# A change to a kernel

A Trainium2 kernel in Tile. Each change is traced through the code before it is run; then its result is given, and at the end why.

## The inputs

From the reference program:

~~~python
kernel_name = 'mk_perceiver_d2_seqx_r4_6a7776'
~~~

The reference program's inputs, by name, type and shape:

~~~text
x: float32 [16, 64, 256]
ctx_1024: float32 [16, 1024, 256]
L0_xattn_Wq: float32 [256, 16, 64]
L0_xattn_bq: float32 [16, 64]
L0_xattn_Wk: float32 [256, 16, 64]
L0_xattn_bk: float32 [16, 64]
L0_xattn_Wv: float32 [256, 16, 64]
L0_xattn_bv: float32 [16, 64]
L0_xattn_Wo: float32 [16, 64, 256]
L0_xattn_bo: float32 [256]
L0_attn_wq: float32 [256, 64]
L0_attn_bq: float32 [64]
L0_attn_wqc: float32 [64, 128]
L0_attn_bqc: float32 [128]
L0_attn_wqr: float32 [256, 128]
L0_attn_bqr: float32 [128]
L0_attn_wkv: float32 [256, 64]
L0_attn_bkv: float32 [64]
L0_attn_wkr: float32 [256, 128]
L0_attn_bkr: float32 [128]
L0_attn_wkc: float32 [64, 128]
L0_attn_bkc: float32 [128]
L0_attn_wv: float32 [64, 256]
L0_attn_bv: float32 [256]
L0_attn_wo: float32 [256, 256]
L0_attn_bo: float32 [256]
L0_ffn_theta: float32 [256, 256]
L0_ffn_phi: float32 [256, 256]
L0_ffn_theta_noise: float32 [256, 256]
L0_ffn_phi_noise: float32 [256, 256]
L1_xattn_gamma_x: float32 [256]
L1_xattn_beta_x: float32 [256]
L1_xattn_gamma_l: float32 [256]
L1_xattn_beta_l: float32 [256]
L1_xattn_Wq: float32 [256, 512]
L1_xattn_Wkv: float32 [256, 1024]
L1_xattn_Wo: float32 [512, 256]
L1_attn_Wq: float32 [256, 1024]
L1_attn_Wk: float32 [256, 1024]
L1_attn_Wv: float32 [256, 1024]
L1_attn_Wpost: float32 [1024, 256]
L1_ffn_Wr: float32 [256, 8]
L1_ffn_W1: float32 [8, 256, 1024]
L1_ffn_W2: float32 [8, 1024, 256]
~~~

## The kernel

This version passes the check below. Parts that the changes do not touch are left out, as marked.

~~~python
from contextlib import ExitStack
import concourse.bass as bass
import concourse.tile as tile
from concourse import mybir
from concourse.masks import make_identity
from concourse._compat import with_exitstack
F32 = mybir.dt.float32
AF = mybir.ActivationFunctionType
ALU = mybir.AluOpType
AX = mybir.AxisListType
P = 128
B, M, D = 16, 64, 256
NTOK = B * M
NT = NTOK // P
NC = D // P
N = 1024
# ... lines 17 to 19 left out
TWO_PI = 6.283185307179586
ROUND = 12582912.0
C_XBQ, C_XBV = 0, 8
C_BQ, C_BKV, C_BQC, C_BKC, C_BQR, C_BQRS, C_BKR, C_BKRS = range(16, 24)
C_GL, C_BL, C_GX, C_BX = 24, 26, 28, 30
C_XBK = 32
NCOL = 48
R_XBO, R_BV, R_BO = 0, 256, 512
NROW = 768
R_XBK, R_XBQ = 0, 1024
NROWB = 2048
# ... lines 31 to 38 stand in the diff
    ctx: ExitStack,
    tc: tile.TileContext,
    x: bass.AP,
    context: bass.AP,
    cols_in: bass.AP,
    rows_in: bass.AP,
    rowsb_in: bass.AP,
    k2_in: bass.AP,
    k4_in: bass.AP,
    k6_in: bass.AP,
    k7_in: bass.AP,
    x_wq: bass.AP,
    x_wk: bass.AP,
    x_wv: bass.AP,
    x_wo: bass.AP,
    a_w1: bass.AP,
    a_w2: bass.AP,
    a_wo: bass.AP,
    f_w: bass.AP,
    l_wq: bass.AP,
    l_wkv: bass.AP,
    l_wo: bass.AP,
    s_wq: bass.AP,
    s_wk: bass.AP,
    s_wv: bass.AP,
    s_wo: bass.AP,
    m_wr: bass.AP,
    m_w1: bass.AP,
    m_w2: bass.AP,
    out: bass.AP,
):
    nc = tc.nc
    glob = ctx.enter_context(tc.tile_pool(name="glob", bufs=1))
    small = ctx.enter_context(tc.tile_pool(name="small", bufs=4))
    ps = ctx.enter_context(tc.tile_pool(name="ps", bufs=3, space=bass.MemoryType.PSUM))
    xs = glob.tile([P, NT, D], F32, tag="xs", name="xs")
    ident = glob.tile([P, P], F32, tag="ident", name="ident")
    cols = glob.tile([P, NCOL], F32, tag="cols", name="cols")
    eps = glob.tile([P, 1], F32, tag="eps", name="eps")
    cstat = glob.tile([P, B * NKT, 2], F32, tag="cstat", name="cstat")
    cshift, crstd = cstat[:, :, 0], cstat[:, :, 1]
    def pin(ins):
        return tc.keep_in_program_order(ins)
    in_order = []
    def matmul(*args, **kwargs):
        ins = nc.tensor.matmul(*args, **kwargs)
        return pin(ins) if in_order else ins
# ... lines 86 to 96 stand in the diff
        t = pool.tile([P, w.shape[0] // P, w.shape[1]], F32, tag="w", name=name)
# ... lines 98 to 104 stand in the diff
        mv = pool.tile([P, n, 2], F32, tag="ln_mv", name=f"mv_{key}")
        rstd = pool.tile([P, n], F32, tag="ln_rstd", name=f"rstd_{key}")
        for t in range(n):
            at(nc.vector.bn_stats(st[:, t, :], src[:, t, :]))
            nc.vector.bn_aggr(mv[:, t, :], st[:, t, :])
        inverse_std(rstd, mv[:, :, 1])
        for t in range(n):
            nc.vector.tensor_scalar(
                dst[:, t, :], src[:, t, :], mv[:, t, 0:1], rstd[:, t : t + 1],
                ALU.subtract, ALU.mult,
            )
    def turn_tile(pool, xn, key, gain=None, shift=None):
        hT = pool.tile([P, NC, P], F32, tag="hT", name=f"hT_{key}")
        pt = bank([P, NC, P], f"lnT_{key}")
        for c in range(NC):
            transpose(pt[:, c, :], xn[:, 0, c * P : (c + 1) * P], ident)
        if gain is None:
            nc.vector.tensor_copy(hT, pt)
        else:
            for c in range(NC):
                nc.scalar.activation(
                    hT[:, c, :], pt[:, c, :], AF.Identity,
                    bias=cols[:, shift + c : shift + c + 1],
                    scale=cols[:, gain + c : gain + c + 1],
                )
        return hT
    def project_tile(dst, w, w0, m, hT):
        for c in range(NC):
            matmul(
                dst, lhsT=w[:, c, w0 : w0 + m], rhs=hT[:, c, :],
                start=(c == 0), stop=(c == NC - 1),
            )
    def soft_exp(pool, s, n, key):
        nmax = small.tile([P, 1], F32, tag="nmax", name=f"nmax_{key}")
        nc.vector.tensor_reduce(nmax, s, AX.X, ALU.max, negate=True)
        pr = pool.tile([P, n], F32, tag="pr", name=f"pr_{key}")
        total = small.tile([P, 1], F32, tag="total", name=f"total_{key}")
        nc.scalar.activation(pr, s, AF.Exp, bias=nmax, scale=1.0, accum_out=total)
        return pr, total
    def soft_norm(pr, total, key):
        inv = small.tile([P, 1], F32, tag="inv", name=f"inv_{key}")
        nc.vector.reciprocal(inv, total)
        nc.vector.tensor_scalar(pr, pr, inv, None, ALU.mult)
    wpool = ctx.enter_context(tc.tile_pool(name="wbig", bufs=4))
    mdram = ctx.enter_context(tc.tile_pool(name="m_dram", bufs=1, space=bass.MemoryType.DRAM))
    stc = ExitStack()
    cpool = stc.enter_context(tc.tile_pool(name="ctx", bufs=6))
    stx = ExitStack()
    x_h = stx.enter_context(tc.tile_pool(name="x_h", bufs=1))
    early = ExitStack()
    side = early.enter_context(tc.tile_pool(name="side", bufs=1, side="right"))
    prep = ExitStack()
    sp = prep.enter_context(tc.tile_pool(name="prep", bufs=1, side="right"))
    def load_half(pool, b, h, name, t=None):
        if t is None:
            t = pool.tile([P, 4, D], F32, tag="ctx", name=f"{name}_{b}_{h}")
# ... lines 161 to 168 left out
    nc.sync.dma_start(out=xs[:, 0, :], in_=x3[:, 0, :])
    nc.sync.dma_start(out=cols, in_=cols_in)
    make_identity(nc, ident)
    nc.gpsimd.memset(eps, EPS)
    wq1 = load_weight(wpool, x_wq, "wq1")
    ctx_tiles = {0: load_ctx(0)}
    wkT1 = wpool.tile([P, 8, D], F32, tag="w", name="wkT1")
# ... lines 176 to 178 left out
    nc.sync.dma_start(out=xs[:, 1:, :], in_=x3[:, 1:, :])
# ... lines 180 to 189 left out
    def norm_x(t):
        xn_x[t] = x_h.tile([P, 1, D], F32, tag="xn_x", name=f"xn_x_{t}")
        layer_norm(x_h, xs[:, t : t + 1, :], xn_x[t], f"x_{t}", 1, pin)
    rowsb = sp.tile([P, NROWB], F32, tag="rowsb", name="rowsb")
    nc.gpsimd.dma_start(out=rowsb, in_=rowsb_in.broadcast_to([P, NROWB]))
    fw = sp.tile([P, NC, 4, D], F32, tag="fw", name="fw")
    nc.gpsimd.dma_start(out=fw, in_=f_w.rearrange("(c p) (k n) -> p c k n", p=P, k=4))
    wv1 = load_weight(wpool, x_wv, "wv1")
    wo1 = load_weight(wpool, x_wo, "wo1")
    nc.gpsimd.dma_start(out=rows, in_=rows_in.broadcast_to([P, NROW]))
# ... lines 200 to 203 left out
    def prepare():
        def bias_weights(k):
            prod = sp.tile([P, 1024], F32, tag="prod", name=f"x_prod_{k}")
            bk_row = rowsb[:, R_XBK : R_XBK + 1024]
            other = wq1[:, k, :] if k < NC else rowsb[:, R_XBQ : R_XBQ + 1024]
            dst = wqb[:, k, :] if k < NC else bqk
            pin(nc.gpsimd.tensor_tensor(prod, other, bk_row, ALU.mult))
            pin(nc.vector.tensor_reduce(dst, prod.rearrange("p (h e) -> p h e", e=64), AX.X, ALU.add))
            nc.vector.tensor_scalar(dst, dst, 0.125, None, ALU.mult)
        def forward_weights(c):
            turns = sp.tile([P, 1024], F32, tag="prod", name=f"f_turns_{c}")
            turns = turns[:, 0 : 2 * D].rearrange("p (k n) -> p k n", k=2)
            for k in range(2):
                pin(nc.gpsimd.tensor_tensor(
                    wcs[:, c, k, :], fw[:, c, 2 * k, :], fw[:, c, 2 * k + 1, :], ALU.add
                ))
                nc.gpsimd.tensor_scalar(
                    turns[:, k, :], wcs[:, c, k, :], 1.0 / TWO_PI, 0.25 if k == 0 else 0.0,
                    ALU.mult, ALU.add,
# ... lines 223 to 240 left out
    def small_stages(t):
        v = {}
        def norm(key):
            v["xn"] = a_one.tile([P, 1, D], F32, tag="xn", name=f"xn_{key}_{t}")
            layer_norm(a_one, xs[:, t : t + 1, :], v["xn"], f"{key}_{t}", 1)
        def turn(key):
            v["hT"] = turn_tile(a_one, v["xn"], f"{key}_{t}")
        def project():
            hT = v["hT"]
# ... lines 250 to 277 left out
        def second():
# ... lines 279 to 302 left out
            v["oT"] = a_one.tile([P, 2, P], F32, tag="oT", name=f"a_oT_{t}")
# ... lines 304 to 315 left out
            pr = a_two.tile([P, 8, 64], F32, tag="pr", name=f"a_pr_{t}_{g}")
# ... lines 317 to 328 left out
        def self_turn(g):
            pr = v.pop(("pr", g))
            pt = bank([P, 4, P], f"a_pt_{t}_{g}")
# ... lines 332 to 335 left out
            v["pT", g] = a_one.tile([P, 4, P], F32, tag="pT", name=f"a_pT_{t}_{g}")
            nc.scalar.copy(v["pT", g], pt)
        def self_attend(g):
            pT = v.pop(("pT", g))
            po = bank([P, P], f"a_po_{t}_{g}")
# ... lines 341 to 385 left out
    st = ExitStack()
    two = st.enter_context(tc.tile_pool(name="x_two", bufs=2))
    qkp = st.enter_context(tc.tile_pool(name="x_qk", bufs=3))
    one = st.enter_context(tc.tile_pool(name="x_one", bufs=1))
    ps_s = st.enter_context(tc.tile_pool(name="x_ps_s", bufs=2, space=bass.MemoryType.PSUM))
    ps_o = st.enter_context(tc.tile_pool(name="x_ps_o", bufs=1, space=bass.MemoryType.PSUM))
    NPAIR = 8
    NSTEP = B * NPAIR
    PER_TILE = 2 * NPAIR
    ctxT, qT, qk, kb, pT, acc, pct, oT, probs, blocks = ({} for _ in range(10))
    def queries(t, g):
        if g == 0:
            qT[t] = one.tile([P, NPAIR, P], F32, tag="qT", name=f"x_qT_{t}")
        pq = bank([P, 4, P], f"x_pq_{t}_{g}")
# ... lines 400 to 447 left out
    def first_context(g):
# ... lines 449 to 451 left out
        src = ctx_tiles[0][h]
        pt = bank([P, 4, P], f"ctxT_0_{g}")
# ... lines 454 to 457 left out
    def turn_context(b, h):
# ... lines 459 to 462 left out
        src = ctx_tiles[b][h].rearrange("p k (c j s) -> p k c j s", c=NC, s=32)
# ... lines 464 to 478 left out
    def scores(s):
# ... lines 480 to 490 left out
        nmax = small.tile([P, 1], F32, tag="nmax", name=f"nmax_x_{s}")
        nc.vector.tensor_reduce(nmax, sc, AX.X, ALU.max, negate=True)
        add = kb[t][:, u, i : i + 1]
        shift = small.tile([P, 1], F32, tag="shift", name=f"shift_x_{s}")
        nc.vector.scalar_tensor_tensor(shift, nmax, add, add, ALU.subtract, ALU.add)
        pr = two.tile([P, N], F32, tag="pr", name=f"pr_x_{s}")
        total = small.tile([P, 1], F32, tag="total", name=f"total_x_{s}")
        nc.scalar.activation(pr, sc, AF.Exp, bias=shift, scale=1.0, accum_out=total)
        probs[s] = pr, total
    def turn_probs(s):
        pr, total = probs.pop(s)
# ... lines 502 to 507 left out
            pT[w] = two.tile([P, 4, 2, NKT, 32], F32, tag="pT", name=f"x_pT_{w}")
# ... lines 509 to 550 left out
    def output(t):
        po = bank([P, D], f"x_out_{t}")
        for i in range(NPAIR):
            matmul(
                po, lhsT=oT[t][:, i, :], rhs=wo1[:, i, :],
# ... lines 556 to 587 left out
    pieces = prepare()
    for s in range(NSTEP):
        b, i = divmod(s, NPAIR)
        t, at = divmod(s, PER_TILE)
# ... lines 592 to 627 left out
        if t and at in (2, 3):
            values(t - 1, at - 2)
        if t and at == 4:
            output(t - 1)
            assert not pieces
            if t == 1:
                prep.close()
                a_one = early.enter_context(tc.tile_pool(name="a_one", bufs=1, side="right"))
                a_two = early.enter_context(tc.tile_pool(name="a_two", bufs=2, side="right"))
            pieces = small_stages(t - 1)
# ... lines 638 to 655 left out
    pieces = small_stages(NT - 1)
    st.close()
    stx.close()
    with ExitStack() as st:
        one = st.enter_context(tc.tile_pool(name="l_one", bufs=1))
        two = st.enter_context(tc.tile_pool(name="l_two", bufs=2))
        prp = st.enter_context(tc.tile_pool(name="l_pr", bufs=2))
        kp = st.enter_context(tc.tile_pool(name="l_k", bufs=1))
        ps_s = st.enter_context(tc.tile_pool(name="l_ps_s", bufs=2, space=bass.MemoryType.PSUM))
        ps_o = st.enter_context(tc.tile_pool(name="l_ps_o", bufs=1, space=bass.MemoryType.PSUM))
        NPAIR = 4
        NSTEP = B * NPAIR
# ... lines 668 to 681 left out
        cnT, kT, qT, vlat, pT, pct, oT, probs, blocks = ({} for _ in range(9))
        xn, hT = {}, {}
# ... lines 684 to 688 left out
        def normalise(qq):
# ... lines 690 to 692 left out
            for k in (2 * g, 2 * g + 1):
                at = 4 * hh + k
                nc.scalar.activation(
                    raw[hh][:, k, :], raw[hh][:, k, :], AF.Identity,
                    bias=cshift[:, at : at + 1], scale=crstd[:, at : at + 1],
                )
        def turn_context(qq):
# ... lines 700 to 704 left out
            pt = bank([P, NC, 2, P], f"l_pt_{qq}")
# ... lines 706 to 710 left out
            for c in range(NC):
                nc.scalar.activation(
                    cnT[hh][:, c, g * 256 : (g + 1) * 256],
                    pt[:, c].rearrange("p k t -> p (k t)"), AF.Identity,
                    scale=cols[:, C_GX + c : C_GX + c + 1],
# ... lines 716 to 728 left out
        def keys(kk, j):
# ... lines 730 to 737 left out
            for i in (2 * g + j,):
                slot = key_slots.pop(0)
# ... lines 740 to 756 left out
            for i in (2 * g, 2 * g + 1):
                kr2, slot = kT[b, i, n]
# ... lines 759 to 763 left out
            mv_l[t] = two.tile([P, 2], F32, tag="ln_mv", name=f"mv_l_{t}")
            nc.vector.bn_stats(st6, xs[:, t, :])
            nc.vector.bn_aggr(mv_l[t], st6)
        def latents(t):
# ... lines 768 to 771 left out
            xn[t] = one.tile([P, 1, D], F32, tag="xn", name=f"l_xn_{t}")
# ... lines 773 to 775 left out
        def turn_latents(t):
            pt = bank([P, NC, P], f"lnT_l_{t}")
            for c in range(NC):
                transpose(pt[:, c, :], xn[t][:, 0, c * P : (c + 1) * P], ident)
            hT[t] = one.tile([P, 2, NC, P], F32, tag="hT", name=f"hT_l_{t}")
            for k in range(2):
                for c in range(NC):
                    nc.scalar.activation(
                        hT[t][:, k, c, :], pt[:, c, :], AF.Identity,
                        bias=cols[:, C_BL + c : C_BL + c + 1] if k == 0 else blx[:, c : c + 1],
                        scale=cols[:, C_GL + c : C_GL + c + 1],
# ... lines 787 to 789 left out
        def queries(t):
            qT[t] = two.tile([P, NPAIR, P], F32, tag="qT", name=f"l_qT_{t}")
            for w, key in ((wq4, "pq"), (wkv4, "pkl")):
                pq = bank([P, NPAIR, P], f"l_{key}_{t}")
# ... lines 794 to 816 left out
        def scores(w):
# ... lines 818 to 827 left out
            for n in range(2):
                for j in range(2):
                    k, slot = kT.pop((b, 2 * g + j, n))
# ... lines 831 to 839 left out
            total = small.tile([P, 4], F32, tag="total4", name=f"total_l_{w}")
            prl = two.tile([P, 2, M], F32, tag="prl", name=f"prl_l_{w}")
            probs[w] = sc, sl, nmaxl, [], prl, total
        def soften(w, h):
            sc, sl, nmaxl, pr, prl, total = probs[w]
            nmax = small.tile([P, 1], F32, tag="nmax2", name=f"nmax_l_{w}_{h}")
            nc.vector.tensor_reduce(nmax, sc[h], AX.X, ALU.max, negate=True)
            nc.vector.tensor_tensor(nmax, nmax, nmaxl[:, h : h + 1], ALU.min)
            pr.append(prp.tile([P, N], F32, tag="pr", name=f"pr_l_{w}_{h}"))
            nc.scalar.activation(
                pr[h], sc[h], AF.Exp, bias=nmax, scale=1.0, accum_out=total[:, 2 * h : 2 * h + 1]
            )
            nc.scalar.activation(
                prl[:, h, :], sl[:, h, :], AF.Exp, bias=nmax, scale=1.0,
                accum_out=total[:, 2 * h + 1 : 2 * h + 2],
            )
        def turn_probs(s):
# ... lines 857 to 859 left out
            sc, sl, nmaxl, pr, prl, total = probs[w]
            inv = total[:, 2 * h : 2 * h + 1]
            nc.vector.tensor_tensor(inv, inv, total[:, 2 * h + 1 : 2 * h + 2], ALU.add)
            nc.vector.reciprocal(inv, inv)
            if h == 0:
                blocks[w] = one.tile([P, 4, 2, NKT, 32], F32, tag="blocks", name=f"l_pb_{w}")
            nc.vector.tensor_scalar(pr[h], pr[h], inv, None, ALU.mult)
            nc.vector.tensor_scalar(prl[:, h, :], prl[:, h, :], inv, None, ALU.mult)
# ... lines 868 to 871 left out
            if h == 1:
                pT[w] = two.tile([P, 4, 2, NKT, 32], F32, tag="pT", name=f"l_pT_{w}")
                pb = blocks.pop(w)
# ... lines 875 to 879 left out
        def turn_latent_probs(w):
            b, g = divmod(w, 2)
            t, u = divmod(b, 2)
            prl = probs.pop(w)[4]
            pt = bank([P, 2, M], f"l_ptl_{w}")
            transpose(
                pt.rearrange("p j q -> p (j q)"), prl.rearrange("p h k -> p (h k)"), ident
            )
            for e in range(2):
                copy(
                    e,
                    plat[64 * u : 64 * u + 64, :, u * M : (u + 1) * M].rearrange(
                        "p (i h) q -> p i h q", h=2
                    )[:, 2 * g : 2 * g + 2, e, :],
                    pt[64 * e : 64 * e + 64],
                )
        sums = ps_o.tile([P, NC, 4, M], F32, tag="o", name="l_po")
        def gather(w, c, k):
            b, g = divmod(w, 2)
            t, u = divmod(b, 2)
            f = slice(c * P, (c + 1) * P)
# ... lines 901 to 905 left out
            if c == NC - 1 and k == NKT - 1:
                if w % 4 == 0:
                    pct[t] = one.tile([P, NC, 8, P], F32, tag="pct", name=f"l_pct_{t}")
                gain = cols[:, C_GX : C_GX + NC].unsqueeze(2)
                nc.vector.tensor_tensor(
                    pct[t][:, :, 4 * g : 4 * g + 4, u * M : (u + 1) * M], sums,
                    gain.unsqueeze(3).broadcast_to([P, NC, 4, M]), ALU.mult,
                )
                del pT[w]
        def values(t):
            oT[t] = one.tile([P, NPAIR, P], F32, tag="oT", name=f"l_oT_{t}")
            pv = bank([P, NPAIR, P], f"l_pv_{t}")
            for i in range(NPAIR):
                for c in range(NC + 1):
                    for h in range(2):
                        e0 = i * P + 64 * h
                        slot = 4 * (i // 2) + 2 * h + i % 2
                        matmul(
                            pv[64 * h : 64 * h + 64, i, :],
                            lhsT=wkv4[:, c, 512 + e0 : 576 + e0] if c < NC
                            else vlat[t][:, e0 : e0 + 64],
                            rhs=pct[t][:, c, slot, :] if c < NC else plat[:, 2 * i + h, :],
                            start=(c == 0), stop=(c == NC),
                        )
            nc.vector.tensor_tensor(
                oT[t], pv, bkv[:, 4:8].unsqueeze(2).broadcast_to([P, NPAIR, P]), ALU.add
            )
        def output(t):
            po = bank([P, D], f"l_out_{t}")
            for i in range(NPAIR):
                matmul(
                    po, lhsT=oT[t][:, i, :], rhs=wo4[:, i, :],
                    start=(i == 0), stop=(i == NPAIR - 1),
                )
            nc.vector.tensor_tensor(xs[:, t, :], po, xs[:, t, :], ALU.add)
        NE = m_w1.shape[0]
        routes = ExitStack()
        rt = {}
        rx = {}
        def open_routes():
# ... lines 946 to 1040 stand in the diff
                selves[t] = make_self_pieces(t, sw["pool"])
            return selves[t]
        def make_self_pieces(t, pool):
            NPAIR = 8
            v = {}
            def tile_of(shape, tag, name):
                return pool.tile(shape, F32, tag=tag, name=f"s_{name}_{t}")
            def norm():
                v["xn"] = tile_of([P, 1, D], "xn", "xn")
# ... lines 1050 to 1055 stand in the diff
                pq = bank([P, 4, P], f"s_p{key}_{t}_{g}")
                for j in range(4):
# ... lines 1058 to 1064 stand in the diff
                if j == 0:
                    v["v"] = tile_of([P, 1024], "v", "v")
                pv = bank([P, 512], f"s_pv_{t}_{j}")
                for c in range(NC):
                    matmul(
                        pv, lhsT=v["hT"][:, c, :], rhs=sw["v"][:, c, j * 512 : (j + 1) * 512],
                        start=(c == 0), stop=(c == NC - 1),
                    )
                copy(1 - j, v["v"][:, j * 512 : (j + 1) * 512], pv)
            def self_scores():
                sc = sw["ps"].tile([P, 2, 4, 2, M], F32, tag="s", name=f"s_s_{t}")
                for g in range(4):
                    for u in range(2):
                        at = slice(u * M, (u + 1) * M)
                        for j in range(2):
                            for h in range(2):
                                r = slice(64 * h, 64 * h + 64)
                                matmul(
                                    sc[64 * j : 64 * j + 64, h, g, u, :],
                                    lhsT=v["q"][r, 2 * g + j, at], rhs=v["k"][r, 2 * g + j, at],
                                    start=True, stop=True,
                                )
                for h in range(2):
                    s3 = sc[:, h].rearrange("p g u k -> p (g u) k")
                    mx = small.tile([P, 8], F32, tag="mx", name=f"s_mx_{t}_{h}")
                    nc.vector.tensor_reduce(mx, s3, AX.X, ALU.max)
                    if h == 0:
                        both = tile_of([P, 2, 8, M], "kT", "pr")
                    pr = v["pr", h] = both[:, h]
# ... lines 1094 to 1100 stand in the diff
                    nc.gpsimd.tensor_tensor(
                        pr, pr, sm.unsqueeze(2).broadcast_to([P, 8, M]), ALU.mult
                    )
            def self_turn(h):
                if h == 0:
                    v["pT"] = tile_of([P, 2, 4, P], "qT", "pT")
                pt = bank([P, 4, P], f"s_pt_{t}_{h}")
                for g in range(4):
                    transpose(
                        pt[:, g, :], v["pr", h][:, 2 * g : 2 * g + 2, :].rearrange("p u k -> p (u k)"),
                        ident,
                    )
                copy(h, v["pT"][:, h], pt)
            def self_attend():
                po = sw["ps"].tile([P, 2, NPAIR, M], F32, tag="s", name=f"s_po_{t}")
                for i in range(NPAIR):
                    for h in range(2):
                        for u in range(2):
                            r = slice(64 * u, 64 * u + 64)
                            e0 = (2 * i + h) * M
                            matmul(
                                po[64 * h : 64 * h + 64, u, i, :], lhsT=v["v"][r, e0 : e0 + M],
                                rhs=v["pT"][r, h, i // 2, (i % 2) * M : (i % 2) * M + M],
                                start=True, stop=True,
# ... lines 1125 to 1131 stand in the diff
                    matmul(
# ... lines 1133 to 1140 stand in the diff
                lambda: heads("q", 1), lambda: heads("k", 1),
                lambda: self_values(0), lambda: self_values(1),
                self_scores,
                lambda: self_turn(0), lambda: self_turn(1),
                self_attend, self_output,
            ]
        def issue_one():
            if pieces:
                pieces.pop(0)()
        fetch(3)
        latent_stats(0)
# ... lines 1152 to 1167 left out
        def weave(items, fill):
            done = 0
            for n, item in enumerate(items):
                item()
                upto = len(fill) * (n + 1) // len(items)
# ... lines 1173 to 1189 left out
        for s in range(NSTEP):
# ... lines 1191 to 1193 left out
            elif s + 1 < NSTEP:
                scores((s + 1) // 2)
            turn_probs(s)
            if s + 1 < NSTEP:
                soften((s + 1) // 2, (s + 1) % 2)
            normalise(s + 7)
            items = [lambda j=j: keys(s + 5, j) for j in range(2)]
            items.append(lambda: turn_context(s + 7))
            own = self_steps(s)
            if own and at in (0, 2):
                items.insert(1, own.pop(0))
            if pieces:
                items.append(issue_one)
            if t and at == 2:
                items.append(lambda: values(t - 1))
            if s % 2 == 0 and s:
                items.append(lambda: turn_latent_probs(s // 2 - 1))
            if t and at == 3:
                items.append(lambda: output(t - 1))
            items += own
            if at == 3:
                items.append(lambda: latent_values(t))
            if t + 1 < NT:
                if at == 2:
                    latent_stats(t + 1)
                elif at == 3:
                    latents(t + 1)
                elif at == 4:
                    items.append(lambda: turn_latents(t + 1))
                elif at == 5:
                    items.append(lambda: queries(t + 1))
            if t >= 2 and at == 4:
                items.append(lambda: route_norm(t - 2))
            w = (s - 2) // 2
            fill = [lambda k=k: gather(w, s % 2, k) for k in range(NKT)] if s >= 2 else []
# ... lines 1229 to 1243 stand in the diff
    NF = FF // P
    CAP = NTOK // NE
    assert CAP == P
    def load_expert(e, pool):
        ws = []
        for k, w in enumerate((m_w1[e], m_w2[e])):
            ws.append(pool.tile([P, w.shape[0] // P, w.shape[1]], F32, tag="w", name=f"w{k + 1}_{e}"))
            nc.sync.dma_start(out=ws[k], in_=w.rearrange("(c p) n -> p c n", p=P))
        return ws
# ... lines 1253 to 1306 stand in the diff
            w1 = experts[e][0]
            h[e] = two.tile([P, NF, P], F32, tag="h", name=f"m_h_{e}")
            for g in range(NF // 4):
                ph = bank([P, 4, P], f"m_ph_{e}_{g}")
                for k in range(4):
                    f0 = (4 * g + k) * P
                    for c in range(NC):
                        matmul(
                            ph[:, k, :], lhsT=w1[:, c, f0 : f0 + P], rhs=xe[e][:, c, :],
# ... lines 1316 to 1327 stand in the diff
                matmul(
                    py, lhsT=h[e][:, f, :], rhs=w2[:, f, :], start=(f == 0), stop=(f == NF - 1)
                )
            res = two.tile([P, D], F32, tag="res", name=f"m_res_{e}")
# ... lines 1332 to 1343 stand in the diff
    def rope(length, dim):
        inv = f(1.0) / f(10000.0) ** (np.arange(0, dim, 2, dtype=f) / f(dim))
        freqs = np.arange(length, dtype=f)[:, None] * inv[None, :]
        emb = np.concatenate([freqs, freqs], axis=-1)
        sign = np.where(np.arange(dim) < dim // 2, f(-1.0), f(1.0))
        return np.cos(emb).astype(f), (np.sin(emb) * sign).astype(f)
    row, feat = np.arange(P), np.arange(D)
    k2 = np.zeros((P, NK2), f)
    cos, sin = rope(M, P)
    k2[:, K2_COS : K2_COS + 64] = cos.T
    k2[:, K2_SIN : K2_SIN + 64] = sin.T
    k2[:, K2_CAUSAL : K2_CAUSAL + 64] = np.where(
        np.arange(M)[None, :] <= row[:, None] % M, f(0.0), f(MASKED)
    )
    k2[:, K2_HEAD : K2_HEAD + 8] = row[:, None] // 16 == np.arange(8)[None, :]
    k2[:, K2_HALF : K2_HALF + D] = (feat[None, :] // 16) % 2 == row[:, None] // 64
    k4 = np.concatenate([np.concatenate([a.T, a.T], axis=0) for a in rope(N, 64)], axis=1)
    k6 = np.zeros((P, NK6), f)
    k6[:, K6_TRI : K6_TRI + P] = row[:, None] < row[None, :]
    k6[:, K6_ONES : K6_ONES + P] = 1.0
# ... lines 1364 to 1371 stand in the diff
        v = np.reshape(v, (-1,))
        return v.reshape(n, -1).T
    def tall(v):
        c = np.zeros((P, 1), np.float32)
        c[: v.size, 0] = v
        return c
    def swapped(w):
        return np.concatenate([w[..., P // 2 :], w[..., : P // 2]], axis=-1)
    bk = np.zeros((P, 8, 2), np.float32)
    for h in range(2):
        bk[64 * h : 64 * h + 64, :, h] = a["L0_xattn_bk"].reshape(8, 2, 64)[:, h, :].T
    cols = np.concatenate(
# ... lines 1384 to 1400 left out
        axis=1,
    )
    rows = np.concatenate(
# ... lines 1404 to 1409 left out
    rowsb = np.concatenate(
        [np.reshape(a["L0_xattn_bk"], (-1,)), np.reshape(a["L0_xattn_bq"], (-1,))]
    )[None, :]
    k2, k4, k6, k7 = _constants(np)
    wqr, wkr = a["L0_attn_wqr"], a["L0_attn_wkr"]
    return [
        ("x", a["x"].reshape(NTOK, D)),
# ... lines 1417 to 1422 left out
        ("k6", k6),
        ("k7", k7),
# ... lines 1425 to 1428 left out
        (
            "a_w1",
            np.concatenate(
                [a["L0_attn_wq"], a["L0_attn_wkv"], wqr, swapped(wqr), wkr, swapped(wkr)], axis=1
            ),
        ),
        ("a_w2", np.concatenate([a["L0_attn_wqc"], a["L0_attn_wkc"], a["L0_attn_wv"]], axis=1)),
        ("a_wo", a["L0_attn_wo"]),
        (
            "f_w",
            np.concatenate(
# ... lines 1440 to 1445 left out
                axis=1,
# ... lines 1447 to 1451 left out
        ("s_wq", a["L1_attn_Wq"]),
        ("s_wk", a["L1_attn_Wk"]),
        ("s_wv", a["L1_attn_Wv"]),
        ("s_wo", a["L1_attn_Wpost"]),
        ("m_wr", a["L1_ffn_Wr"]),
# ... lines 1457 to 1459 left out
def kernel(**inputs):
# ... lines 1461 to 1466 left out
    arrays, args = {}, []
    for name, a in _layout(_np, {k: _np.asarray(v) for k, v in inputs.items()}):
        a = _np.ascontiguousarray(a)
        arrays[f"in_{name}_dram"] = a
        args.append(
            nc.dram_tensor(
                f"in_{name}_dram", a.shape, _mybir.dt.from_np(a.dtype), kind="ExternalInput"
# ... lines 1474 to 1480 left out
~~~

## The check

Each version is built for the chip and then run in the instruction-level simulator with its race detector on. The run must end, and the outputs must be finite and agree with the reference within bounds. A version can fail by a data race, a semaphore race, a deadlock, NaN or inf, wrong values, a read of memory that it has not written, or a refusal by the build. The simulator fills memory that was never written with NaN and refuses most reads of bytes that still belong to an earlier tile. Tile gives a tile its slot at its first write; tiles of one tag take their slots in the order in which the code first writes them, while other ready work may be reordered; a deadlock over slots is found when the kernel is built.

## Change 1, to the kernel above

~~~diff
--- before.py
+++ after.py
@@ -31,8 +31,9 @@
 A_WQ, A_WKV, A_WQR, A_WQRS, A_WKR, A_WKRS = 0, 64, 128, 256, 384, 512
 K2_COS, K2_SIN, K2_CAUSAL, K2_HEAD, K2_HALF = 0, 64, 128, 192, 200
 NK2 = 456
-K6_TRI, K6_ONES, K6_DESC, K6_PLACE, K6_META = 0, 128, 256, 264, 272
-NK6 = 288
+K6_TRI, K6_ONES, K6_DESC, K6_PLACE, K6_META, K6_IOTA = 0, 128, 256, 264, 272, 288
+NK6 = 416
+NK7 = 2048
 NOWHERE = 4096.0
 @with_exitstack
 def kernel_body(
@@ -86,11 +87,17 @@
     def transpose(*args, **kwargs):
         ins = nc.tensor.transpose(*args, **kwargs)
         return pin(ins) if in_order else ins
+    act_in_order = []
+    def activation(*args, **kwargs):
+        ins = nc.scalar.activation(*args, **kwargs)
+        return pin(ins) if act_in_order else ins
     def bank(shape, name):
         return ps.tile(shape, F32, tag="p", name=name)
     def copy(n, dst, src):
         if n % 2:
-            nc.scalar.copy(dst, src)
+            ins = nc.scalar.copy(dst, src)
+            if act_in_order:
+                pin(ins)
         else:
             nc.vector.tensor_copy(dst, src)
     def load_weight(pool, w, name):
@@ -98,7 +105,7 @@
         nc.gpsimd.dma_start(out=t, in_=w.rearrange("(c p) n -> p c n", p=P))
         return t
     def inverse_std(dst, var):
-        nc.scalar.activation(dst, var, AF.Sqrt, bias=eps, scale=1.0)
+        activation(dst, var, AF.Sqrt, bias=eps, scale=1.0)
         nc.vector.reciprocal(dst, dst)
     def layer_norm(pool, src, dst, key, n=NT, at=lambda ins: ins):
         st = pool.tile([P, n, 6], F32, tag="ln_st", name=f"st_{key}")
@@ -946,95 +953,125 @@
             rt["x"] = one
             rp = rt["pool"] = routes.enter_context(tc.tile_pool(name="m_route", bufs=1, side="right"))
             rt["k6"] = rp.tile([P, NK6], F32, tag="k6", name="k6")
-            nc.sync.dma_start(out=rt["k6"], in_=k6_in)
             rt["wr"] = rp.tile([P, NC, NE], F32, tag="wr", name="wr")
-            nc.sync.dma_start(out=rt["wr"], in_=m_wr.rearrange("(c p) n -> p c n", p=P))
-            rt["hot"] = rp.tile([P, NT, NE], F32, tag="hot", name="m_hot")
-            for name, at, n in (("norm", 0, D), ("rest", 0, D), ("meta", D, 2)):
+            rt["hot"] = rp.tile([P, NE], F32, tag="hot", name="m_hot")
+            rt["before"] = rp.tile([P, NE], F32, tag="before", name="m_before")
+            for name, n in (("norm", D), ("rest", D), ("meta", 2)):
                 rt[name] = mdram.tile([NTOK, n], F32, tag=name, name=f"m_{name}")
-                nc.gpsimd.dma_start(
-                    out=rt[name], in_=k7_in[:, at : at + n].broadcast_to([NTOK, n])
-                )
+        def load_routes():
+            pin(nc.gpsimd.dma_start(out=rt["k6"], in_=k6_in))
+            pin(nc.gpsimd.dma_start(out=rt["wr"], in_=m_wr.rearrange("(c p) n -> p c n", p=P)))
+        def start_table(name):
+            dst = rt[name].rearrange("t d -> (t d)").rearrange("(a b) -> a b", b=NK7)
+            k = 1 if name == "meta" else 0
+            pin(nc.gpsimd.dma_start(
+                out=dst, in_=k7_in[k : k + 1, :].broadcast_to([dst.shape[0], NK7])
+            ))
         def route_norm(t):
             rx[t] = rt["x"].tile([P, 1, D], F32, tag="xn", name=f"m_x_{t}")
             layer_norm(rt["pool"], xs[:, t : t + 1, :], rx[t], f"m_{t}", 1)
         def meta(t):
             return rt["k6"][:, K6_META + 2 * t : K6_META + 2 * t + 2]
+        hm = {}
+        def route_turn(t):
+            hm[t] = turn_tile(rt["h"], rx[t], f"m_{t}")
         def route(t):
-            hm = turn_tile(rt["h"], rx[t], f"m_{t}")
             pr = bank([P, NE], f"m_logits_{t}")
+            h = hm.pop(t)
             for c in range(NC):
                 matmul(
-                    pr, lhsT=hm[:, c, :], rhs=rt["wr"][:, c, :], start=(c == 0), stop=(c == NC - 1)
+                    pr, lhsT=h[:, c, :], rhs=rt["wr"][:, c, :], start=(c == 0), stop=(c == NC - 1)
                 )
             prob = rt["pool"].tile([P, NE], F32, tag="prob", name=f"m_prob_{t}")
             nmax = small.tile([P, 1], F32, tag="nmax", name=f"m_nmax_{t}")
             total = small.tile([P, 1], F32, tag="total", name=f"m_total_{t}")
-            top, hot = meta(t)[:, 0:1], rt["hot"][:, t, :]
+            top, hot = meta(t)[:, 0:1], rt["hot"]
             desc = rt["k6"][:, K6_DESC : K6_DESC + NE]
             nc.vector.tensor_reduce(nmax, pr, AX.X, ALU.max, negate=True)
-            nc.scalar.activation(prob, pr, AF.Exp, bias=nmax, scale=1.0, accum_out=total)
+            activation(prob, pr, AF.Exp, bias=nmax, scale=1.0, accum_out=total)
             soft_norm(prob, total, f"m_{t}")
             nc.vector.tensor_reduce(top, prob, AX.X, ALU.max)
             nc.vector.scalar_tensor_tensor(hot, prob, top, desc, ALU.is_equal, ALU.mult)
             nc.vector.tensor_reduce(total, hot, AX.X, ALU.max)
             nc.vector.tensor_scalar(hot, desc, total, None, ALU.is_equal)
-        def place(t):
-            pool, hot = rt["pool"], rt["hot"]
+        def scatter(dst, at, src):
+            pin(nc.gpsimd.indirect_dma_start(
+                out=dst, out_offset=bass.IndirectOffsetOnAxis(ap=at, axis=0),
+                in_=src, in_offset=None, bounds_check=NTOK - 1, oob_is_err=False,
+            ))
+        def place(t, send=None):
+            pool, hot, before = rt["pool"], rt["hot"], rt["before"]
             pr = bank([P, NE], f"m_rank_{t}")
-            for k in range(t):
+            if t:
                 matmul(
-                    pr, lhsT=rt["k6"][:, K6_ONES : K6_ONES + P], rhs=hot[:, k, :],
-                    start=(k == 0), stop=False,
+                    pr, lhsT=rt["k6"][:, K6_ONES : K6_ONES + P], rhs=before,
+                    start=True, stop=False,
                 )
             matmul(
-                pr, lhsT=rt["k6"][:, K6_TRI : K6_TRI + P], rhs=hot[:, t, :],
-                start=(t == 0), stop=True,
-            )
+                pr, lhsT=rt["k6"][:, K6_TRI : K6_TRI + P], rhs=hot, start=(t == 0), stop=True,
+            )
+            if send is not None:
+                slot = pool.tile([P, NE], F32, tag="slot", name=f"m_slot_{t}")
+                iota = rt["k6"][:, K6_IOTA : K6_IOTA + P].unsqueeze(1)
+                nc.vector.scalar_tensor_tensor(slot, pr, 1.0, hot, ALU.add, ALU.mult)
+                for e0, e1 in ((0, 2), (2, NE)):
+                    shape = [P, e1 - e0, P]
+                    nc.vector.tensor_tensor(
+                        send[:, e0:e1, :], slot[:, e0:e1].unsqueeze(2).broadcast_to(shape),
+                        iota.broadcast_to(shape), ALU.is_equal,
+                    )
             keep = pool.tile([P, NE], F32, tag="keep", name=f"m_keep_{t}")
             at = pool.tile([P, NE], F32, tag="at", name=f"m_at_{t}")
-            one = small.tile([P, 2], F32, tag="one", name=f"m_one_{t}")
-            idx = pool.tile([P, 2], mybir.dt.int32, tag="idx", name=f"m_idx_{t}")
-            nc.vector.scalar_tensor_tensor(
-                keep, pr, float(P), hot[:, t, :], ALU.is_lt, ALU.mult
-            )
+            val = small.tile([P, 1], F32, tag="one", name=f"m_one_{t}")
+            idx, idx2 = (
+                pool.tile([P, 1], mybir.dt.int32, tag=f"idx{k}", name=f"m_idx{k}_{t}")
+                for k in range(2)
+            )
+            nc.vector.scalar_tensor_tensor(keep, pr, float(P), hot, ALU.is_lt, ALU.mult)
             nc.vector.tensor_tensor(at, pr, rt["k6"][:, K6_PLACE : K6_PLACE + NE], ALU.add)
+            if t == 0:
+                nc.vector.tensor_copy(before, hot)
+            elif t < NT - 1:
+                nc.vector.tensor_tensor(before, before, hot, ALU.add)
             nc.vector.tensor_tensor(at, at, keep, ALU.mult)
-            nc.vector.tensor_reduce(one[:, 0:1], at, AX.X, ALU.add)
-            nc.vector.tensor_scalar(idx[:, 0:1], one[:, 0:1], NOWHERE, None, ALU.add)
-            nc.vector.tensor_reduce(one[:, 1:2], keep, AX.X, ALU.add)
+            nc.vector.tensor_reduce(val, at, AX.X, ALU.add)
+            nc.vector.tensor_scalar(idx, val, NOWHERE, None, ALU.add)
+            nc.vector.tensor_reduce(val, keep, AX.X, ALU.add)
             nc.vector.tensor_scalar(
-                idx[:, 1:2], one[:, 1:2], NOWHERE, meta(t)[:, 1:2], ALU.mult, ALU.add
-            )
-            for k, dst, src in (
-                (0, rt["norm"], rx.pop(t)[:, 0, :]), (0, rt["meta"], meta(t)),
-                (0, rt["rest"], xs[:, t, :]), (1, out, xs[:, t, :]),
-            ):
-                nc.gpsimd.indirect_dma_start(
-                    out=dst, out_offset=bass.IndirectOffsetOnAxis(ap=idx[:, k : k + 1], axis=0),
-                    in_=src, in_offset=None, bounds_check=NTOK - 1, oob_is_err=False,
-                )
+                idx2, val, NOWHERE, meta(t)[:, 1:2], ALU.mult, ALU.add
+            )
+            if send is None:
+                scatter(rt["norm"], idx, rx.pop(t)[:, 0, :])
+            scatter(rt["meta"], idx, meta(t))
+            scatter(rt["rest"], idx, xs[:, t, :])
+            scatter(out, idx2, xs[:, t, :])
         SELF_AT = [(8,), (9, 10), (11,), (12,), (0,), (1, 2), (3, 4), (5, 6, 7)]
         ws = ExitStack()
         sw = {}
         selves = {}
+        later = []
         def self_pools():
             open_routes()
             wp = ws.enter_context(tc.tile_pool(name="s_w", bufs=4, side="right"))
             sw["pool"] = ws.enter_context(tc.tile_pool(name="s_one", bufs=1, side="right"))
             sw["ps"] = ps_s
             rt["h"] = sw["pool"]
-            for name, w in (("q", s_wq), ("k", s_wk), ("v", s_wv), ("o", s_wo)):
-                sw[name] = load_weight(wp, w, f"w{name}5")
+            def load(name, w):
+                sw[name] = wp.tile([P, w.shape[0] // P, w.shape[1]], F32, tag="w", name=f"w{name}5")
+                pin(nc.gpsimd.dma_start(out=sw[name], in_=w.rearrange("(c p) n -> p c n", p=P)))
+            weights = (("q", s_wq), ("k", s_wk), ("v", s_wv), ("o", s_wo))
+            later.extend([lambda n=n, w=w: load(n, w) for n, w in weights])
+            later.append(load_routes)
+            later.extend([lambda n=n: start_table(n) for n in ("norm", "rest", "meta")])
         def self_steps(s):
             t, at = divmod(s, PER_TILE)
             items = []
-            if t >= 2 and at in (5, 6):
-                items.append(lambda: (route if at == 5 else place)(t - 2))
+            if t >= 2 and at >= 5:
+                items.append(lambda: (route_turn, route, place)[at - 5](t - 2))
             n = SELF_AT[at]
             t1 = t - (1 if at >= 4 else 2)
-            if t1 == NT - 2:
-                n = {6: (0,), 7: (1,)}.get(at, ())
+            if t1 == NT - 2 and at == 7:
+                n = (5,)
             return items + ([self_pieces(t1)[k] for k in n] if t1 >= 0 else [])
         def self_pieces(t):
             if t not in selves:
@@ -1050,6 +1087,7 @@
                 layer_norm(pool, xs[:, t : t + 1, :], v["xn"], f"s_{t}", 1)
             def turn():
                 v["hT"] = turn_tile(pool, v["xn"], f"s_{t}")
+                nc.gpsimd.tensor_tensor(v["xn"][:, 0, :], xs[:, t, :], v["xn"][:, 0, :], ALU.add)
             def heads(key, g):
                 if g == 0:
                     v[key] = tile_of([P, NPAIR, P], f"{key}T", f"{key}T")
@@ -1058,7 +1096,7 @@
                     project_tile(pq[:, j, :], sw[key], (4 * g + j) * P, P, v["hT"])
                 dst = v[key][:, 4 * g : 4 * g + 4, :]
                 if key == "q":
-                    nc.scalar.mul(dst, pq, 0.125)
+                    activation(dst, pq, AF.Copy, scale=0.125)
                 else:
                     nc.vector.tensor_copy(dst, pq)
             def self_values(j):
@@ -1094,7 +1132,7 @@
                     nc.vector.tensor_tensor(
                         pr, s3, mx.unsqueeze(2).broadcast_to([P, 8, M]), ALU.subtract
                     )
-                    nc.scalar.activation(pr, pr, AF.Exp)
+                    activation(pr, pr, AF.Exp)
                     sm = small.tile([P, 8], F32, tag="sm", name=f"s_sm_{t}_{h}")
                     nc.vector.tensor_reduce(sm, pr, AX.X, ALU.add)
                     nc.vector.reciprocal(sm, sm)
@@ -1125,7 +1163,7 @@
                             )
                 v["oT"] = tile_of([P, NPAIR, P], "kT", "oT")
                 for u in range(2):
-                    nc.scalar.activation(v["oT"][:, :, u * M : (u + 1) * M], po[:, u], AF.Gelu)
+                    activation(v["oT"][:, :, u * M : (u + 1) * M], po[:, u], AF.Gelu)
             def self_output():
                 po = bank([P, D], f"s_out_{t}")
                 for i in range(NPAIR):
@@ -1133,8 +1171,7 @@
                         po, lhsT=v["oT"][:, i, :], rhs=sw["o"][:, i, :],
                         start=(i == 0), stop=(i == NPAIR - 1),
                     )
-                nc.vector.tensor_tensor(v["xn"][:, 0, :], po, v["xn"][:, 0, :], ALU.add)
-                nc.gpsimd.tensor_tensor(xs[:, t, :], xs[:, t, :], v["xn"][:, 0, :], ALU.add)
+                nc.vector.tensor_tensor(xs[:, t, :], po, v["xn"][:, 0, :], ALU.add)
             return [
                 norm, turn,
                 lambda: heads("q", 0), lambda: heads("k", 0),
@@ -1229,15 +1266,20 @@
             if s % 2 == 0 and s < PER_TILE + 4:
                 items, fill = items + fill, []
             weave(items, fill)
-            if not pieces and not sw:
+            if later:
+                later.pop(0)()
+            if not pieces and not rt:
                 early.close()
                 self_pools()
-        assert not pieces
+        assert not pieces and not later
+        before = self_pieces(NT - 2)
+        before[8]()
+        turn_latent_probs(NSTEP // 2 - 1)
         for c in range(NC):
             for k in range(NKT):
                 gather(NSTEP // 2 - 1, c, k)
-        turn_latent_probs(NSTEP // 2 - 1)
         values(NT - 1)
+        before[6]()
         output(NT - 1)
     stc.close()
     FF = m_w1.shape[2]
@@ -1253,54 +1295,80 @@
     with ExitStack() as st:
         one = st.enter_context(tc.tile_pool(name="m_one", bufs=1))
         two = st.enter_context(tc.tile_pool(name="m_two", bufs=2))
-        more = st.enter_context(tc.tile_pool(name="w_more", bufs=8))
-        experts = {e: load_expert(e, wpool if e < 2 else more) for e in range(6)}
+        more = st.enter_context(tc.tile_pool(name="w_more", bufs=6))
+        big = st.enter_context(tc.tile_pool(name="m_big", bufs=1))
+        xr = big.tile([P, NE, D], F32, tag="xr", name="m_xr")
+        nc.gpsimd.dma_start(out=xr, in_=rt["norm"].rearrange("(e p) d -> p e d", p=P))
+        experts = {e: load_expert(e, wpool if e < 2 else more) for e in range(5)}
+        send = [big.tile([P, NE, P], F32, tag=f"send{k}", name=f"m_send_{k}") for k in range(2)]
+        part = big.tile([P, NE, NC, P], F32, tag="part", name="m_part")
+        def turn_rows(g):
+            pt = bank([P, 2, NC, P], f"m_xp_{g}")
+            for k in range(2):
+                e = 2 * g + k
+                for c in range(NC):
+                    f = slice(c * P, (c + 1) * P)
+                    matmul(pt[:, k, c, :], lhsT=xr[:, e, f], rhs=ident, start=True, stop=False)
+                    matmul(
+                        pt[:, k, c, :], lhsT=rx[NT - 2][:, 0, f], rhs=send[0][:, e, :],
+                        start=False, stop=True,
+                    )
+            copy(1, part[:, 2 * g : 2 * g + 2], pt)
         with ExitStack() as tail:
-            ps_s = tail.enter_context(tc.tile_pool(name="s_ps", bufs=2, space=bass.MemoryType.PSUM))
-            sw["ps"] = ps_s
+            act_in_order.append(True)
+            sw["ps"] = tail.enter_context(
+                tc.tile_pool(name="s_ps", bufs=2, space=bass.MemoryType.PSUM)
+            )
             sp = tail.enter_context(tc.tile_pool(name="s_last", bufs=1))
             rt["x"] = rt["h"] = two
-            before, last = self_pieces(NT - 2), make_self_pieces(NT - 1, sp)
+            last = make_self_pieces(NT - 1, sp)
             last[0]()
-            for n in (2, 3, 4, 5):
-                before[n]()
+            before[7]()
             last[1]()
-            before[6]()
+            before[9]()
+            before[10]()
             last[2]()
             last[3]()
-            before[7]()
+            before[11]()
             last[4]()
             last[5]()
-            before[8]()
-            for n in (6, 7, 8):
-                last[n]()
-            for n in (9, 10, 11, 12):
-                before[n]()
+            last[8]()
+            last[6]()
+            last[7]()
+            before[12]()
             route_norm(NT - 2)
-            for n in (9, 10):
-                last[n]()
+            last[9]()
+            last[10]()
+            last[11]()
+            route_turn(NT - 2)
             route(NT - 2)
-            last[11]()
-            place(NT - 2)
             last[12]()
             route_norm(NT - 1)
+            place(NT - 2, send[0])
+            turn_rows(0)
+            turn_rows(1)
+            route_turn(NT - 1)
+            turn_rows(2)
             route(NT - 1)
-            place(NT - 1)
+            turn_rows(3)
+            place(NT - 1, send[1])
         ws.close()
-        one = st.enter_context(tc.tile_pool(name="m_big", bufs=1))
-        xr = one.tile([P, NE, D], F32, tag="xr", name="m_xr")
-        rr = one.tile([P, NE, D], F32, tag="rr", name="m_rr")
-        mm = one.tile([P, NE, 2], F32, tag="mm", name="m_mm")
-        to = one.tile([P, NE], mybir.dt.int32, tag="to", name="m_to")
-        for e in range(NE):
-            nc.sync.dma_start(out=xr[:, e, :], in_=rt["norm"][e * P : (e + 1) * P, :])
+        rr = big.tile([P, NE, D], F32, tag="rr", name="m_rr")
+        mm = big.tile([P, NE, 2], F32, tag="mm", name="m_mm")
+        to = big.tile([P, NE], mybir.dt.int32, tag="to", name="m_to")
         nc.sync.dma_start(out=mm, in_=rt["meta"].rearrange("(e p) k -> p e k", p=P))
         nc.sync.dma_start(out=rr, in_=rt["rest"].rearrange("(e p) d -> p e d", p=P))
         nc.vector.tensor_copy(to, mm[:, :, 1])
         xe, h = {}, {}
-        def turn_rows(e):
-            if e < NE:
-                xe[e] = turn_tile(two, xr[:, e : e + 1, :], f"e_{e}")
+        def add_rows(e):
+            pt = bank([P, NC, P], f"m_xl_{e}")
+            for c in range(NC):
+                matmul(
+                    pt[:, c, :], lhsT=rx[NT - 1][:, 0, c * P : (c + 1) * P],
+                    rhs=send[1][:, e, :], start=True, stop=True,
+                )
+            xe[e] = two.tile([P, NC, P], F32, tag="xe", name=f"m_xe_{e}")
+            nc.vector.tensor_tensor(xe[e], pt, part[:, e], ALU.add)
         def hidden(e):
             if e == NE:
                 return
@@ -1316,12 +1384,13 @@
                             start=(c == 0), stop=(c == NC - 1),
                         )
                 nc.scalar.activation(h[e][:, 4 * g : 4 * g + 4, :], ph, AF.Relu)
-        turn_rows(0)
-        turn_rows(1)
+        add_rows(0)
+        add_rows(1)
         hidden(0)
         for e in range(NE):
             hidden(e + 1)
-            turn_rows(e + 2)
+            if e + 2 < NE:
+                add_rows(e + 2)
             w2 = experts.pop(e)[1]
             py = bank([P, D], f"m_py_{e}")
             for f in range(NF):
@@ -1332,12 +1401,9 @@
             nc.vector.scalar_tensor_tensor(
                 res, py, mm[:, e, 0:1], rr[:, e, :], ALU.mult, ALU.add
             )
-            nc.gpsimd.indirect_dma_start(
-                out=out, out_offset=bass.IndirectOffsetOnAxis(ap=to[:, e : e + 1], axis=0),
-                in_=res, in_offset=None, bounds_check=NTOK - 1, oob_is_err=False,
-            )
-            if e < 2:
-                experts[e + 6] = load_expert(e + 6, wpool)
+            scatter(out, to[:, e : e + 1], res)
+            if e + 5 < NE:
+                experts[e + 5] = load_expert(e + 5, wpool if e < 2 else more)
     routes.close()
 def _constants(np):
     f = np.float32
@@ -1364,8 +1430,9 @@
     k6[:, K6_DESC : K6_DESC + 8] = 8 - np.arange(8)
     k6[:, K6_PLACE : K6_PLACE + 8] = P * np.arange(8) - NOWHERE
     k6[:, K6_META + 1 : K6_META + 16 : 2] = P * np.arange(8)[None, :] + row[:, None]
-    k7 = np.zeros((1, D + 2), f)
-    k7[0, D + 1] = NOWHERE
+    k6[:, K6_IOTA : K6_IOTA + P] = row[None, :] + 1
+    k7 = np.zeros((2, NK7), f)
+    k7[1, 1::2] = NOWHERE
     return k2, np.ascontiguousarray(k4), k6, k7
 def _layout(np, a):
     def columns(v, n):
~~~

### Trace

1. The hunks in order:
- Constants: `K6_IOTA` 288, `NK6` 416, `NK7` 2048.
- Helpers: `activation` and `copy` pin ACT work once `act_in_order` is filled. `inverse_std` uses it.
- Routing: `hot` becomes [P, NE] and `before` is new. `load_routes` and `start_table` become deferred DMAs. `route` is split into `route_turn` and `route`, linked by `hm`. `scatter` is pinned. `place` gains `send`.
- Schedule: weights load through `later`. `self_steps` runs `route_turn`, `route`, `place` at `at` 5, 6, 7, and the t1 = 6 entries change.
- Self pieces: the residual add moves into `turn`, and `self_output` writes `xs` directly.
- Loop end: `later.pop(0)`, then `before[8]` and `before[6]` run early.
- Tail: `send`, `part` and `add_rows` are new; `xr` moves up and `turn_rows` is rewritten. `w_more` has 6 slots and five experts are preloaded.
- `_constants`: iota columns, and k7 as [2, 2048].

2. Constants. META occupies 272 to 288 and IOTA 288 to 416, so `NK6` = 416 is exact. The table fill views `rt["norm"]` [1024, 256] as 262144 / 2048 = 128 rows. `meta` has 1024 * 2 / 2048 = 1 row. `k7[1, 1::2] = NOWHERE` puts NOWHERE in the odd column of each pair, as the old `k7[0, D + 1]` did. This closes.

3. Are the deferred loads written before their first read? Let `self_pools` run at the end of step k. One entry of `later` then runs at the end of each of steps k+1 to k+8: q, k, v, o, `load_routes`, norm, rest, meta. The length of `pieces` is in a line left out, but `self_pieces(0)` at step 12 reads `sw["pool"]`, so k is at most 11.
With k = 11, q is traced at the end of step 12 and read at 13 (piece 2). k is traced at the end of 13 and read at 14 (piece 3). v is traced at 14 and read at 15 (piece 6). o is traced at 15 and read at 19 (piece 12). The routing constants are traced at 16 and the tables by 19, before `route(0)` at 22 and `place(0)` at 23. Every write precedes its read.

4. `hot` and `before`. `route(t)` writes `hot`; `place(t)` reads it in the rank matmul and in `keep`, then folds it into `before`. The next `route` comes eight steps later in the loop, and in the tail the order is `route(6)`, `place(6)`, `route(7)`, `place(7)`. The matmul reads `before` ahead of the update, so it holds the sum over tiles 0 to t-1. At t = 0 it is not read, and `tensor_copy(before, hot)` fills it. This closes.

5. The split of `route`. `hm[t] = turn_tile(rt["h"], rx[t], f"m_{t}")` is now one item, and `h = hm.pop(t)` with the two logits matmuls is another. `turn_tile` allocates `hT = pool.tile([P, NC, P], F32, tag="hT", ...)`. The pool is `rt["h"] = sw["pool"]`, which is `tc.tile_pool(name="s_one", bufs=1, side="right")`. What else uses tag `hT` of `s_one`? The self piece does: `v["hT"] = turn_tile(pool, v["xn"], f"s_{t}")`, with `make_self_pieces(t, sw["pool"])`. Both share one slot.

6. Does the live range of `hT_m` now cross a write of `hT_s`? Run step s = 21, with t = 2 and at = 5. `self_steps(21)` builds items = [`route_turn(0)`]. Then n = `SELF_AT[5]` = (1, 2) and t1 = 2 - 1 = 1, so own = [`route_turn(0)`, turn of self tile 1, `heads("q", 0)` of self tile 1]. The insertion `own.pop(0)` applies only for at in (0, 2), so `items += own` keeps that order.
In code order:
- `route_turn(0)` writes `hT_m_0` into the only slot.
- The self turn asks for `hT_s_1`, same pool and tag.
- `heads("q", 0)` reads `hT_s_1` into a bank named `s_pq_1_0`.
- At step 22 (at = 6), `route(0)` reads `hT_m_0` into bank `m_logits_0`.
The slot is needed before its first tenant's last reader is even reached.

7. Can the scheduler pull `route(0)` forward and free the slot? Its matmuls need `hT_m_0`, `wr` and a bank. That bank is `bank([P, NE], "m_logits_0")`, tag `p` in pool `ps`. The bank of `heads("q", 0)` is also tag `p`: `pq = bank([P, 4, P], ...)`. Tiles of one tag are first written in code order, so `s_pq_1_0` must be first written before `m_logits_0`. The first write of `s_pq_1_0` is `project_tile(..., v["hT"])`, which needs `hT_s_1`.

The cycle is therefore:
- `hT_s_1` waits for the release of `hT_m_0`, which depends on all its accessors.
- The last accessors of `hT_m_0` are the matmuls into `m_logits_0`.
- `m_logits_0` must come after the first write of `s_pq_1_0`.
- `s_pq_1_0` reads `hT_s_1`.

No engine choice or timing breaks it. Three `p` banks do not help, because order rather than count blocks. Pinned PE instructions would only add the same order; whether `in_order` is set here is in lines left out and is not needed.

8. Was this closed in the earlier version? There `route(t - 2)` at at = 5 held the turn and both logits matmuls in one item ahead of self pieces 1 and 2, so `hT_m` was finished before `hT_s` was wanted. The split removed exactly that. The cycle repeats for t = 2 to 7.

9. Remaining places.
- The residual: `xn` becomes xs + LN(xs) after the transposes read it, then `xs = po + xn`, the same sum as before. `xn` lived to `self_output` already.
- Early `before[8]`: the loop now runs pieces 0 to 5 of tile 6, so q and k exist. Its PSUM comes from `l_ps_s`, still open.
- In the tail, the two `rx` tiles fit the two `xn` slots of `m_two`. `hT_m` of tiles 6 and 7 are in `m_two`, apart from `last` in `s_last` and from `before`, so the cycle does not occur there.
- `send[k]` matches slot rank + 1 against row + 1; a rank of 128 or more matches nothing, as `keep` demands. The rows of `xr` for tiles 6 and 7 are zero, so the added one-hot products complete them.
- Each `turn_rows` bank is 2 * 2 * 128 fp32 = 2 KiB, one bank, and each column range runs its start/stop pair to the end before the next opens.
- Six `w_more` slots serve experts 2 to 4 (two tiles each). Experts 5 and 6 go to `wpool` after experts 0 and 1 pop, and expert 7 to `more` after expert 2 pops.

10. Weighing. The arithmetic and the deferred loads hold up. The fault is the single `hT` slot of `s_one`, held by `route_turn(0)` across the self turn of tile 1 while the logits bank is queued behind that tile's query bank. It follows from code order on every schedule, and slot deadlocks are found when the kernel is built, so it is met before any simulated access. The forecast is a deadlock at build.

Verdict before the run: it deadlocks (chance of passing: 7 in 100).

### Result

The version deadlocked.

~~~text
DeadlockException: Deadlock detected!
Tile w1_0_14776 (needed by I-14777, InstDMACopy from kernel.py::1293) is waiting for a slot of tag 'w' of pool 'wbig' (bufs=4); all of that tag's slots are held by k4_7847, l_ctx_spare_7849, wkv4_7040, wqo4_7042.
Tile mv_l_6_12480 (needed by I-12482, InstBNStatsAggregate from kernel.py::773) is waiting for a slot of tag 'ln_mv' of pool 'l_two' (bufs=2); all of that tag's slots are held by mv_l_4_10717, mv_l_5_11599.
Tile l_xn_4_10874 (needed by I-10875, InstTensorScalarPtr from kernel.py::780) is waiting for a slot of tag 'xn' of pool 'l_one' (bufs=1); all of that tag's slots are held by m_x_0_10129.
Tile hT_s_1_10226 (needed by I-10230, InstTensorCopy from kernel.py::129) is waiting for a slot of tag 'hT' of pool 's_one' (bufs=1); all of that tag's slots are held by hT_m_0_10220.
Tile l_pT_11_10385 (needed by I-10386, InstDMACopy from kernel.py::884) is waiting for a slot of tag 'pT' of pool 'l_two' (bufs=2); all of that tag's slots are held by l_pT_10_10162, l_pT_9_9966.
Tile l_ctx_8_0_10495 (needed by I-10496, InstDMACopy from kernel.py::168) is waiting for a slot of tag 'ctx' of pool 'ctx' (bufs=6); all of that tag's slots are held by l_ctx_4_1_9037, l_ctx_5_1_9431, l_ctx_6_0_9614, l_ctx_6_1_9820, l_ctx_7_0_10057, l_ctx_7_1_10270.
If the tiles on a line above must be live at the same time, raise bufs= for their tag or give some of them another tag.
  line 1544, in kernel: with _tile.TileContext(nc) as tc:
~~~

## Trying a fix

Steps 5 to 7 of the trace already found this fault. In the message, `hT_s_1_10226` waits for the one `hT` slot of `s_one`, held by `hT_m_0_10220`, the tile that `route_turn(0)` leaves for `route(0)` one step later.

~~~diff
--- before.py
+++ after.py
@@ -121,6 +121,6 @@
                 ALU.subtract, ALU.mult,
             )
-    def turn_tile(pool, xn, key, gain=None, shift=None):
-        hT = pool.tile([P, NC, P], F32, tag="hT", name=f"hT_{key}")
+    def turn_tile(pool, xn, key, gain=None, shift=None, tag="hT"):
+        hT = pool.tile([P, NC, P], F32, tag=tag, name=f"hT_{key}")
         pt = bank([P, NC, P], f"lnT_{key}")
         for c in range(NC):
@@ -975,5 +975,5 @@
         hm = {}
         def route_turn(t):
-            hm[t] = turn_tile(rt["h"], rx[t], f"m_{t}")
+            hm[t] = turn_tile(rt["h"], rx[t], f"m_{t}", tag="v")
         def route(t):
             pr = bank([P, NE], f"m_logits_{t}")
~~~

The routing tile moves to tag `v`. Self tile 0 last reads `v` at step 18, `hT_m_0` uses the slot at 21 and 22, and `v` of tile 1 comes at 23; the pattern repeats every eight steps. The 4 KiB slot holds the 1 KiB tile, so `s_one` does not grow, and in `m_two` the tag only changes its name. The remaining risk is a second fault in the tail that the deadlock hid; a pass is likely. Chance of passing: 80 in 100.

The patched version passed the check.

The pass confirms that the deadlock is gone and that the tail hid no second fault for the check; the patched version was not run on a chip. The patch cures the fault for the check and keeps the split. In exchange, the first write of the self `v` waits for `route`'s last read. Putting `route` ahead of the self turn in `self_steps` is another place to mend, at the price of the split.

## Why change 1 failed

The deciding rule stands with the check: tiles of one tag are first written in code order, so a tile in a single slot has to reach its last reader without help from the next tile of that tag. Before the change, one item held the routing turn and both logits matmuls, ahead of the self turn, and that protected these lines.

On a chip. The build stops while the instructions are being ordered, so no program exists and nothing reaches a chip.

The trace in hindsight. Steps 5 to 7 decided it, and they hold. Step 7's bank edge is not named by the message, and whether `in_order` is set stands in left-out lines, as that step says. Step 3's bound on k rests on the use at step 12, because the length of `pieces` is left out. The patched version keeps the lines of steps 2 to 4 and 9 and passes, so no fault in them shows in the check.

To carry over. When one work item that fills and consumes a single-slot tile is split in two, list every other first write of that pool and tag issued between the halves, and check whether the second half is ordered behind work that needs the other tile.
